# A change to a kernel

A Trainium2 kernel in raw Bass. Each change is traced through the code before it is run; then its result is given, and at the end why.

## The inputs

From the reference program:

~~~python
kernel_name = 'mk_vit_tower_d2_tok_img1024_r4_8de3d7'
~~~

The reference program's inputs, by name, type and shape:

~~~text
x: float32 [128, 3, 128, 128]
L0_tok_pixel_masks: float32 [4, 1, 168, 168]
L0_tok_conv_w: float32 [256, 3, 14, 14]
L0_tok_class_emb: float32 [256]
L0_tok_la_ln_q_g: float32 [256]
L0_tok_la_ln_q_b: float32 [256]
L0_tok_la_wq: float32 [256, 256]
L0_tok_la_ln_kv_g: float32 [256]
L0_tok_la_ln_kv_b: float32 [256]
L0_tok_la_wkv: float32 [256, 512]
L0_tok_la_proj_w: float32 [256, 256]
L0_tok_la_proj_b: float32 [256]
L0_tok_ga_ln_q_g: float32 [256]
L0_tok_ga_ln_q_b: float32 [256]
L0_tok_ga_wq: float32 [256, 256]
L0_tok_ga_ln_kv_g: float32 [256]
L0_tok_ga_ln_kv_b: float32 [256]
L0_tok_ga_wkv: float32 [256, 512]
L0_tok_ga_proj_w: float32 [256, 256]
L0_tok_ga_proj_b: float32 [256]
L0_tok_mod_w: float32 [256, 256]
L0_tok_mod_b: float32 [256]
L0_attn_Wq: float32 [256, 256]
L0_attn_bq: float32 [256]
L0_attn_Wk: float32 [256, 256]
L0_attn_bk: float32 [256]
L0_attn_Wv: float32 [256, 256]
L0_attn_bv: float32 [256]
L0_attn_Wo: float32 [256, 256]
L0_ffn_router_w: float32 [256, 8]
L0_ffn_w1: float32 [8, 256, 1024]
L0_ffn_b1: float32 [8, 1024]
L0_ffn_w2: float32 [8, 1024, 256]
L0_ffn_b2: float32 [8, 256]
L0_ffn_gamma: float32 [8, 256]
L0_ffn_beta: float32 [8, 256]
L1_attn_Wqkv: float32 [768, 256]
L1_attn_Wout: float32 [256, 256]
L1_ffn_base_W: float32 [256, 256]
L1_ffn_base_b: float32 [256]
L1_ffn_shared_A: float32 [16, 256]
L1_ffn_shared_B: float32 [256, 16]
L1_ffn_routed_A: float32 [6, 16, 256]
L1_ffn_routed_B: float32 [6, 256, 16]
L1_ffn_router_W: float32 [6, 256]
L1_ffn_router_b: float32 [6]
~~~

## The kernel

This version passes the check below. Parts that the changes do not touch are left out, as marked.

~~~python
from contextlib import ExitStack
import concourse.bass as bass
from concourse import mybir
ALU = mybir.AluOpType
ACT = mybir.ActivationFunctionType
AX = mybir.AxisListType.X
F32 = mybir.dt.float32
F32R = mybir.dt.float32r
U32 = mybir.dt.uint32
P = 128
C = 256
CH = C // P
# ... lines 13 to 21 left out
E, FF = 8, 1024
FC = FF // P
BT = 2
NB = T // BT
BW = BT * P
PIECES = 8
# ... lines 28 to 36 left out
def vision_tower(nc, d, out):
    ctx = ExitStack()
    with ctx:
        def sb(name, shape, dt=F32, scope=None):
            return (scope or ctx).enter_context(nc.sbuf_tensor(name, shape, dt))
        sems = {}
        def sem(name):
            if name not in sems:
                sems[name] = ctx.enter_context(nc.semaphore(name))
            return sems[name]
# ... lines 47 to 51 left out
        iota = sb("iota", [P, 8])
# ... lines 53 to 66 left out
        wkv_raw = sb("wkv_raw", [P, CH, 2 * C], F32, tok)
        wkv_hi = sb("wkv_hi", [P, CH, 2 * C], F32R, tok)
        wkv_lo = sb("wkv_lo", [P, CH, 2 * C], F32R, tok)
        xraw = sb("xraw", [P, NP, KC, P], F32, tok)
        x_hi = sb("x_hi", [P, NP, KC * P], F32R, tok)
        x_lo = sb("x_lo", [P, NP, KC * P], F32R, tok)
        pe_sb = sb("pe_sb", [P, NP * C], F32, tok)
        xn = sb("xn", [P, NP * C], F32, tok)
        xg_hi = sb("xg_hi", [P, 2, C], F32R, tok)
        xg_lo = sb("xg_lo", [P, 2, C], F32R, tok)
        kv_sb = sb("kv_sb", [P, NP + 1, 2 * C], F32, tok)
        prod = sb("prod", [P, (NP + 1) * C], F32, tok)
        vprod = sb("vprod", [P, (NP + 1) * C], F32, tok)
        red = sb("red", [P, C], F32, tok)
        redn = sb("redn", [P, C], F32, tok)
        red_sum = sb("red_sum", [P, C], F32, tok)
        redT = sb("redT", [P, C], F32, tok)
        q_sb = sb("q_sb", [P, C], F32, tok)
        g_q = red_sum
        sc = sb("sc", [P, (NP + 1) * H8], F32, tok)
        smax = sb("smax", [P, H8], F32, tok)
        pr = sb("pr", [P, NP * H8], F32, tok)
        den = sb("den", [P, H8], F32, tok)
        rden = sb("rden", [P, H8], F32, tok)
        attn = sb("attn", [P, (NP + 1) * H8], F32, tok)
        agg = sb("agg", [P, C], F32, tok)
        aggT = sb("aggT", [P, C], F32, tok)
        local = sb("local", [P, NW * C], F32, tok)
        w_q = sb("w_q", [P, CH, C], F32, tok)
        w_proj = sb("w_proj", [P, CH, C], F32, tok)
        w_mod = sb("w_mod", [P, CH, C], F32, tok)
        w_gq = sb("w_gq", [P, CH, C], F32, tok)
        w_gkv = sb("w_gkv", [P, CH, 2 * C], F32, tok)
        w_gproj = sb("w_gproj", [P, CH, C], F32, tok)
        vecs = sb("vecs", [P, 2 * len(VECS)], F32, tok)
        rows = sb("rows", [P, len(ROWS) * C], F32, tok)
        localT = sb("localT", [P, 2, C], F32, tok)
        gnT = wc_raw[:, 0:2, :]
        tok.close()
        w_raw = sb("w_raw", [P, 4 * CH * FF])
        w1raw = [w_raw[:, i * CH * FF:(i + 1) * CH * FF] for i in range(2)]
        w2raw = [w_raw[:, (2 + i) * CH * FF:(3 + i) * CH * FF] for i in range(2)]
        s_slot = [w_raw[:, 2 * C + i * T * C:2 * C + (i + 1) * T * C] for i in range(3)]
        a_w = [sb(f"a_w{i}", [P, CH, QKV]) for i in range(2)]
        a_wo = [sb(f"a_wo{i}", [P, CH, C]) for i in range(2)]
        att = ExitStack()
        a_bias = sb("a_bias", [64, QKV], F32, att)
        bias_r = sb("bias_r", [64, QKV], F32R, att)
        a_xn = sb("a_xn", [P, 2, C], F32, att)
        a_xT = sb("a_xT", [P, 2, C], F32, att)
        a_qkv = sb("a_qkv", [P, T, QKV], F32, att)
        a_s = sb("a_s", [P, T * T * H16], F32, att)
        a_prod = sb("a_prod", [P, 4, T * C], F32, att)
        g_kv = a_prod[:, 0:2, :].rearrange("p a b -> p (a b)")[:, 0:NW * 2 * C]\
            .rearrange("p (n c) -> p n c", n=NW)
        a_p = sb("a_p", [P, T * T * H16], F32, att)
        a_max = sb("a_max", [P, T * H16], F32, att)
        a_den = sb("a_den", [P, T * H16], F32, att)
        a_rden = sb("a_rden", [P, T * H16], F32, att)
        a_o = sb("a_o", [P, T * C], F32, att)
# ... lines 127 to 136 stand in the diff
        xT_lo = sb("xT_lo", [P, CH, T * P], F32R, moe)
        gel = sb("gel", [P, 2, BW], F32, moe)
        hid_hi = sb("hid_hi", [P, FC, BW], F32R, moe)
        hid_lo = sb("hid_lo", [P, FC, BW], F32R, moe)
        b1 = [sb(f"b1_{i}", [P, FC], F32, moe) for i in range(2)]
        b2 = [sb(f"b2_{i}", [P, C], F32, moe) for i in range(2)]
        gam = [sb(f"gam{i}", [P, C], F32, moe) for i in range(2)]
        beta = sb("beta", [E, C], F32, moe)
        w_rt = sb("w_rt", [P, CH, E], F32, moe)
        lg = sb("lg", [P, T, E], F32, moe)
        top = sb("top", [P, T, 8], F32, moe)
        topi = sb("topi", [P, T, 8], U32, moe)
# ... lines 149 to 154 stand in the diff
        gates = sb("gates", [P, T, E], F32, moe)
        gat_e = sb("gat_e", [P, E * T], F32, moe)
        gT = sb("gT", [E, T, P], F32, moe)
        xb = sb("xb", [P, BT * C], F32, moe)
        res = sb("res", [P, BT * C], F32, moe)
        nr = sb("nr", [P, 2, BT * C], F32, moe)
        gm = sb("gm", [P, BT * C], F32, moe)
        bst = sb("bst", [P, BT, 6], F32, moe)
        bmv = sb("bmv", [P, BT, 2], F32, moe)
# ... lines 164 to 169 stand in the diff
        z_b = sb("z_b", [LOW, C], F32, lora)
        z_base = sb("z_base", [P, CH, C], F32, lora)
        z_rows = sb("z_rows", [P, C + E6], F32, lora)
        z_xn = sb("z_xn", [P, 2, C], F32, lora)
        z_xT = sb("z_xT", [P, T, C], F32, lora)
        z = sb("z", [P, T, ZW], F32, lora)
        z_s = sb("z_s", [P, T, LOW], F32, lora)
        z_l = sb("z_l", [P, T, E6], F32, lora)
        z_max = sb("z_max", [P, T], F32, lora)
        z_p = sb("z_p", [P, T, E6], F32, lora)
        z_g = sb("z_g", [P, T, 8], F32, lora)
        z_top = sb("z_top", [P, T, 8], F32, lora)
        z_topi = sb("z_topi", [P, T, 8], U32, lora)
        z_topf = sb("z_topf", [P, T, 2], F32, lora)
        z_tw = sb("z_tw", [P, T, 2], F32, lora)
        z_sum = sb("z_sum", [P, T], F32, lora)
        z_rec = sb("z_rec", [P, T], F32, lora)
        z_hot = sb("z_hot", [P, 2, T, E6], F32, lora)
        z_sw = sb("z_sw", [P, T, E6], F32, lora)
        z_sT = sb("z_sT", [P, 2, P], F32, lora)
        z_o = sb("z_o", [P, T, C], F32, lora)
        lora.close()
        block = ctx.enter_context(nc.Block())
        def phase(eng, n):
            eng.drain().then_inc(sem("phase_ended"), 1)
            eng.wait_ge(sem("phase_ended"), 5 * n)
        def mm3(pe, dst, a, b, start, stop):
            pe.matmul(dst, a[0], b[0], start=start, stop=False)
            pe.matmul(dst, a[0], b[1], start=False, stop=False)
            return pe.matmul(dst, a[1], b[0], start=False, stop=stop)
        def mm_rows(pe, dst, aT, w, a, b):
            for c in range(CH):
                last = pe.matmul(dst, aT[:, c * P:(c + 1) * P], w[:, c, a:b], start=(c == 0), stop=(c == CH - 1))
            return last
        def turn(pe, dst, src):
            for c in range(CH):
                last = pe.transpose(dst[:, c * P:(c + 1) * P], src[:, c * P:(c + 1) * P], ident[:, :])
            return last
        class Chain:
            def __init__(self, eng, name):
                self.eng, self.sem, self.n = eng, sem(name), 0
            def __call__(self, ins):
                ins.then_inc(self.sem, 1)
                self.n += 1
                self.eng.wait_ge(self.sem, self.n)
        SET = {"class": 1, "attention 0": 2, "experts": 1, "attention 1": 0, "low rank": 1}
        BEFORE = {"class": 0, "attention 0": 0, "experts": 1, "attention 1": NW, "low rank": 2}
        BATCHES = [("class", 0, NW), ("attention 0", 0, NW - 1), ("class", NW, T), ("attention 0", NW - 1, NW), ("attention 0", NW, T),
                   ("experts", 0, T), ("attention 1", 0, T), ("low rank", 0, T)]
        def batch_of(which, part):
            n = [i for i, b in enumerate(BATCHES) if b[0] == which][part]
            return (NW + n,) + BATCHES[n][1:] + (SET[which],)
        def inverse_std(pool, n, a=0, b=T, i=0):
            pool.wait_ge(sem("var_made"), n + 1)
            pool.tensor_tensor(rstd[i][:, a:b], veps[i][:, a:b], mhalf[:, a:b], ALU.pow).then_inc(sem("rstd_made"), 1)
        def shift_of(dve, n, a=0, b=T, i=0):
            dve.wait_ge(sem("rstd_made"), n + 1)
            dve.scalar_tensor_tensor(out=nmr[i][:, a:b], in0=mv[i][:, a:b, 0], scalar=-1.0, in1=rstd[i][:, a:b],
                                     op0=ALU.mult, op1=ALU.mult).then_inc(sem("nmr_made"), 1)
        def tile_stats(dve, which, t, src):
# ... lines 230 to 234 left out
        def add_eps(dve, which, part):
            n, a, b, i = batch_of(which, part)
            dve.wait_ge(sem(f"aggr_made{i}"), T * BEFORE[which] + b)
            dve.tensor_scalar(veps[i][:, a:b], mv[i][:, a:b, 1], 1e-5, None, ALU.add).then_inc(sem("var_made"), 1)
        def end_stats(dve, which, part=0):
            add_eps(dve, which, part)
            shift_of(dve, *batch_of(which, part))
        def normalized_scales(act, which, part=0):
            act.wait_ge(sem("nmr_made"), batch_of(which, part)[0] + 1)
# ... lines 244 to 453 left out
        def token_out(dve, n, b=1):
# ... lines 455 to 457 left out
            tile_stats(dve, "attention 0", n, h_at(n))
# ... lines 459 to 521 left out
        def round_dve(dve, n, first, last):
# ... lines 523 to 529 left out
            for k in range(NP):
# ... lines 531 to 533 left out
                if not last and k == 5:
                    shift_of(dve, n + 1)
# ... lines 536 to 616 left out
        def act_end(act):
# ... lines 618 to 626 left out
                    act.wait_ge(sem("q_done"), NW + 1)
                    act.activation(g_q[:, :], bank(4), ACT.Copy, scale=C ** -0.5).then_inc(sem("q_made"), 1)
                if s >= 2:
                    copy_gkv(act, s - 1)
                if s == 2:
                    exponent(act, NW - 1)
                if s == 6:
                    copy_aggT(act, NW - 1)
            copy_gkv(act, NW - 1)
            normalized_scales(act, "attention 0", 0)
            norm_x(act, 0, 0)
            norm_x(act, 0, 1)
            for t in range(NW):
                copy_xT(act, 0, t)
                if t == 0:
                    normalized_scales(act, "class", 1)
                    norm_g(act, NW)
                if t + 2 == NW - 1:
                    normalized_scales(act, "attention 0", 1)
                if t + 2 < NW:
                    norm_x(act, 0, t + 2)
                if t:
                    copy_qkv(act, 0, t - 1)
                if t == 1:
                    affine_g(act, NW)
                if t == 2:
                    copy_gkv(act, NW)
                if t == 3:
                    exponent(act, NW)
                if t == 6:
                    copy_aggT(act, NW)
            copy_qkv(act, 0, NW - 1)
            normalized_scales(act, "attention 0", 2)
            norm_x(act, 0, NW)
            copy_xT(act, 0, NW)
            copy_qkv(act, 0, NW)
        def pool_end(pool):
            inverse_std(pool, *batch_of("class", 0))
            inverse_std(pool, *batch_of("attention 0", 0))
            value_prod(pool, NW - 1)
            inverse_std(pool, *batch_of("class", 1))
            pool_scores(pool, 0, 0, 2)
            inverse_std(pool, *batch_of("attention 0", 1))
            value_prod(pool, NW)
            pool_scores(pool, 0, 2, 5)
            inverse_std(pool, *batch_of("attention 0", 2))
            pool_scores(pool, 0, 5, T)
        def dve_end(dve, link):
            add_eps(dve, "class", 0)
            copy_localT(dve, NW - 2)
            shift_of(dve, *batch_of("class", 0))
            score(dve, NW - 1)
            token_out(dve, NW - 2)
            add_eps(dve, "attention 0", 0)
            weigh(dve, NW - 1)
            shift_of(dve, *batch_of("attention 0", 0))
            split_bias(dve)
            aggregate(dve, NW - 1)
            add_local(dve, NW - 1)
            local_stats(dve, NW - 1)
# ... lines 687 to 699 stand in the diff
            dve_scores(dve, link, 0, 3)
            dve.wait_ge(sem("cls_bias"), 1)
            dve.wait_ge(sem("proj_done"), NW + 1)
            dve.tensor_tensor(h_at(NW), bank(7), redT[:, :], ALU.add).then_inc(sem("patch_made"), 1)
            dve.wait_ge(sem("patch_made"), NW + 1)
            tile_stats(dve, "attention 0", NW, h_at(NW))
            add_eps(dve, "attention 0", 2)
            dve_scores(dve, link, 0, 4)
            shift_of(dve, *batch_of("attention 0", 2))
            for t in range(5, T + 1):
                dve_scores(dve, link, 0, t)
        ENDS = {"qkv_made": 2 * T, "s_made": 2, "exp_made": 2, "p_made": 2}
        HALF = T // 2
        VALUES_ON_POOL = (0, 2, 5, 8)
        SUMS_ON_DVE = (1, 3, 6, 9)
        def seen(layer, name, count):
            return count + layer * ENDS.get(name, T)
        def keys(layer, t):
            return T if layer == 0 else t + 1
        def score_jobs(layer, t):
            jobs = [("row", t + 1, t % 3 == 2 if layer == 0 else t % 2 == 1)]
            if layer == 0 and t:
                jobs.append(("column", t, True))
            return jobs
        def pool_jobs(layer):
            return [(t, kind, n) for t in range(T) for kind, n, pooled in score_jobs(layer, t) if pooled]
        def of_query(x, t, n):
            return x[:, t * T * H16:(t * T + n) * H16]
        def score_products(eng, kind, t, n, slot):
            first, second = (C, 0) if kind == "row" else (0, C)
            return eng.tensor_tensor(slot[:, 0:n * C].rearrange("p (s c) -> p s c", s=n), a_qkv[:, 0:n, first:first + C],
                                     a_qkv[:, t, second:second + C].unsqueeze(1).broadcast_to([P, n, C]), ALU.mult)
        def score_place(kind, t, n):
            s4 = a_s[:, :].rearrange("p (t s h) -> p t s h", t=T, s=T)
            return s4[:, t, 0:n, :] if kind == "row" else s4[:, 0:n, t, :]
        def value_products(eng, layer, t, slot):
            n = keys(layer, t)
            return eng.tensor_tensor(slot[:, 0:n * C].rearrange("p (s h d) -> p s h d", s=n, d=D16),
                                     a_qkv[:, 0:n, 2 * C:3 * C].rearrange("p s (h d) -> p s h d", d=D16),
                                     of_query(a_p, t, n).rearrange("p (s h) -> p s h", s=n).unsqueeze(3)
                                     .broadcast_to([P, n, H16, D16]), ALU.mult)
        VALUES_ON_DVE = [t for t in range(T) if t not in VALUES_ON_POOL]
        def value_slot(t):
            if t in VALUES_ON_POOL:
                return a_prod[:, 2 + VALUES_ON_POOL.index(t) % 2, :]
            return a_prod[:, VALUES_ON_DVE.index(t) % 2, :]
        def wait_value_slot(eng, layer, t):
            mine = VALUES_ON_POOL if t in VALUES_ON_POOL else VALUES_ON_DVE
            i = mine.index(t)
            if i >= 2:
                eng.wait_ge(sem("a_o_turned"), seen(layer, "o_turned", mine[i - 2] + 1))
        def pool_scores(pool, layer, first, last):
            before = len(pool_jobs(0)) * layer
            for i, (t, kind, n) in enumerate(pool_jobs(layer)):
                if first <= t < last:
                    pool.wait_ge(sem("a_qkv_made"), seen(layer, "qkv_made", 2 * t + 1))
                    if i >= 2:
                        pool.wait_ge(sem("a_pool_prod_used"), before + i - 1)
                    score_products(pool, kind, t, n, s_slot[1 + i % 2]).then_inc(sem("a_pool_prod_made"), 1)
        def pool_attention(pool, layer):
            if layer == 1:
                inverse_std(pool, *batch_of("attention 1", 0))
                pool_scores(pool, layer, 0, T)
            for t in VALUES_ON_POOL:
                if t in (VALUES_ON_POOL[0], VALUES_ON_POOL[2]):
# ... lines 765 to 770 stand in the diff
                pe.wait_ge(sem("ones_made"), 5)
                pe.wait_ge(sem("bias_split"), 2)
            turn_x(pe, layer, 0)
        def turn_x(pe, layer, t):
            pe.wait_ge(sem("a_xn_made"), seen(layer, "xn_made", t + 1))
            if t >= 2:
                pe.wait_ge(sem("a_xT_made"), seen(layer, "xT_made", t - 1))
            turn(pe, bank(t % 2), a_xn[:, t % 2, :]).then_inc(sem("a_turned"), 1)
        def project_tile(pe, layer, t, turn_next):
            if turn_next:
                turn_x(pe, layer, t + 1)
            pe.wait_ge(sem("a_xT_made"), seen(layer, "xT_made", t + 1))
            if t >= 2:
                pe.wait_ge(sem("a_qkv_made"), seen(layer, "qkv_made", 2 * (t - 1)))
            for dst, a, b in ((bank(2 + t % 2, 0, 2 * C), 0, 2 * C), (bank(4 + t % 2), 2 * C, 3 * C)):
                if layer == 0:
                    pe.matmul(dst, pick[:, :], bias_r[:, a:b], start=True, stop=False)
                for c in range(CH):
                    last = pe.matmul(dst, a_xT[:, t % 2, c * P:(c + 1) * P], a_w[layer][:, c, a:b],
                                     start=(layer == 1 and c == 0), stop=(c == CH - 1))
            last.then_inc(sem("a_qkv_done"), 1)
        def pe_attention(pe, layer):
            wo = a_wo[layer]
            def turn_o(t):
                if t >= 2:
                    pe.wait_ge(sem("a_oT_made"), seen(layer, "oT_made", t - 1))
                if t in SUMS_ON_DVE:
                    pe.wait_ge(sem("a_o_made"), len(SUMS_ON_DVE) * layer + SUMS_ON_DVE.index(t) + 1)
                    turn(pe, bank(t % 2), a_o[:, t * C:(t + 1) * C]).then_inc(sem("a_o_turned"), 1)
                    return
                if t in VALUES_ON_POOL:
                    pe.wait_ge(sem("a_pool_values_made"), len(VALUES_ON_POOL) * layer + VALUES_ON_POOL.index(t) + 1)
                else:
                    summed = [q for q in VALUES_ON_DVE if q not in SUMS_ON_DVE]
                    pe.wait_ge(sem("a_dve_values_made"), len(summed) * layer + summed.index(t) + 1)
                ns = keys(layer, t)
                for c in range(CH):
                    for k in range(ns):
                        last = pe.matmul(bank(t % 2, c * P, (c + 1) * P), value_slot(t)[:, k * C + c * P:k * C + (c + 1) * P],
                                         ident[:, :], start=(k == 0), stop=(k == ns - 1))
                last.then_inc(sem("a_o_turned"), 1)
            if layer == 1:
                pe_start_attention(pe, layer)
                for t in range(T):
                    project_tile(pe, layer, t, t + 1 < T)
            def project_o(t):
                pe.wait_ge(sem("a_oT_made"), seen(layer, "oT_made", t + 1))
                if t >= 2:
                    pe.wait_ge(sem("a_h_made"), seen(layer, "h_made", t - 1))
                mm_rows(pe, bank(6 + t % 2), a_oT[:, t % 2, :], wo, 0, C).then_inc(sem("a_o_done"), 1)
            for t in range(T):
                turn_o(t)
                if t:
                    project_o(t - 1)
            project_o(T - 1)
        def norm_x(act, layer, t):
            if t >= 2:
                act.wait_ge(sem("a_turned"), seen(layer, "turned", t - 1))
            normalize(act, a_xn[:, t % 2, :], h_at(t), t, SET[f"attention {layer}"]).then_inc(sem("a_xn_made"), 1)
        def copy_xT(act, layer, t):
            act.wait_ge(sem("a_turned"), seen(layer, "turned", t + 1))
            if t >= 2:
                act.wait_ge(sem("a_qkv_done"), seen(layer, "qkv_done", t - 1))
            act.activation(a_xT[:, t % 2, :], bank(t % 2), ACT.Copy).then_inc(sem("a_xT_made"), 1)
        def copy_qkv(act, layer, t):
            act.wait_ge(sem("a_qkv_done"), seen(layer, "qkv_done", t + 1))
            act.activation(a_qkv[:, t, 0:2 * C], bank(2 + t % 2, 0, 2 * C), ACT.Copy).then_inc(sem("a_qkv_made"), 1)
            act.activation(a_qkv[:, t, 2 * C:3 * C], bank(4 + t % 2), ACT.Copy).then_inc(sem("a_qkv_made"), 1)
        def act_attention(act, layer):
            if layer == 1:
                normalized_scales(act, "attention 1")
                norm_x(act, 1, 0)
                norm_x(act, 1, 1)
                for t in range(T):
                    copy_xT(act, 1, t)
                    if t + 2 < T:
                        norm_x(act, 1, t + 2)
                    if t:
                        copy_qkv(act, 1, t - 1)
                copy_qkv(act, 1, T - 1)
            for g in range(2):
                part = slice(g * HALF * T * H16, (g + 1) * HALF * T * H16)
                act.wait_ge(sem("a_s_made"), seen(layer, "s_made", g + 1))
                act.activation(a_p[:, part], a_s[:, part], ACT.Exp, scale=D16 ** -0.5).then_inc(sem("a_exp_made"), 1)
            for t in range(T):
                act.wait_ge(sem("a_o_turned"), seen(layer, "o_turned", t + 1))
# ... lines 857 to 862 stand in the diff
            dve.wait_ge(sem("bias_split"), 1)
            dve.tensor_tensor(bias_r[32:64, :], a_bias[32:64, :], bias_r[32:64, :], ALU.subtract)\
               .then_inc(sem("bias_split"), 1)
        def clip(dve, link, layer, kind, t, n):
            if layer == 1:
                st = score_place(kind, t, n)
                link(dve.tensor_scalar(st, st, -40.0, 40.0, ALU.max, ALU.min))
        def add_up(dve, kind, t, n, slot):
            return dve.tensor_reduce(score_place(kind, t, n), slot[:, 0:n * C].rearrange(
                "p (s h d) -> p s h d", s=n, d=D16), AX, ALU.add)
        def dve_scores(dve, link, layer, t):
            if t < T:
                dve.wait_ge(sem("a_qkv_made"), seen(layer, "qkv_made", 2 * t + 1))
                for kind, n, on_pool in score_jobs(layer, t):
                    if not on_pool:
                        link(score_products(dve, kind, t, n, s_slot[0]))
                        link(add_up(dve, kind, t, n, s_slot[0]))
                        clip(dve, link, layer, kind, t, n)
            before = len(pool_jobs(0)) * layer
            for i, (at, kind, n) in enumerate(pool_jobs(layer)):
                if at == t - 1:
                    dve.wait_ge(sem("a_pool_prod_made"), before + i + 1)
                    add_up(dve, kind, at, n, s_slot[1 + i % 2]).then_inc(sem("a_pool_prod_used"), 1)
                    dve.wait_ge(sem("a_pool_prod_used"), before + i + 1)
                    clip(dve, link, layer, kind, at, n)
        def dve_attention(dve, layer, link):
            if layer == 1:
                end_stats(dve, "attention 1")
                link(dve.memset(a_s[:, :], NEG4))
                for t in range(T + 1):
                    dve_scores(dve, link, 1, t)
            s4 = a_s[:, :].rearrange("p (t s h) -> p t s h", t=T, s=T)
            p4 = a_p[:, :].rearrange("p (t s h) -> p t s h", t=T, s=T)
            if layer == 0:
                link(dve.memset(s4[:, 0, T - 1, :], NEG4))
                link(dve.memset(s4[:, T - 1, 0, :], NEG4))
            def half(x, g):
                return x[:, g * HALF * H16:(g + 1) * HALF * H16].rearrange("p (t h) -> p t h", t=HALF)
            def over_s(x, g):
                return half(x, g).unsqueeze(2).broadcast_to([P, HALF, T, H16])
            for g in range(2):
                s_g = s4[:, g * HALF:(g + 1) * HALF]
                link(dve.tensor_reduce(half(a_max, g), s_g.rearrange("p t s h -> p t h s"), AX, ALU.max))
                dve.tensor_tensor(s_g, s_g, over_s(a_max, g), ALU.subtract).then_inc(sem("a_s_made"), 1)
            for g in range(2):
                p_g = p4[:, g * HALF:(g + 1) * HALF]
                dve.wait_ge(sem("a_exp_made"), seen(layer, "exp_made", g + 1))
                link(dve.tensor_reduce(half(a_den, g), p_g.rearrange("p t s h -> p t h s"), AX, ALU.add))
                link(dve.reciprocal(half(a_rden, g), half(a_den, g)))
                dve.tensor_tensor(p_g, p_g, over_s(a_rden, g), ALU.mult).then_inc(sem("a_p_made"), 1)
            dve.wait_ge(sem("a_p_made"), seen(layer, "p_made", 2))
            added = 0
            for t in VALUES_ON_DVE:
                wait_value_slot(dve, layer, t)
                ins = value_products(dve, layer, t, value_slot(t))
                if t in SUMS_ON_DVE:
                    link(ins)
                    dve.tensor_reduce(a_o[:, t * C:(t + 1) * C],
                                      value_slot(t)[:, 0:keys(layer, t) * C].rearrange("p (s c) -> p c s", c=C), AX, ALU.add)\
                       .then_inc(sem("a_o_made"), 1)
# ... lines 923 to 942 left out
        def spread(dve, link, tf, w, hots, dst, n):
            for j in range(2):
                link(dve.tensor_tensor(hots[:, j], iota[:, 0:n].unsqueeze(1).broadcast_to([P, T, n]),
# ... lines 946 to 948 left out
        STEPS = 2 * NB * FC
        LAG = 2
        START = {"gelu_made": 2, "hid_made": 2, "down_made": FC, "res_made": 2, "gm_made": 2}
        def made(name, count):
            return count + START.get(name, 0)
        def where(j):
            par, r = divmod(j, NB * FC)
            b, fc = divmod(r, FC)
            return par, b, fc, par * NB + b
        def pe_experts(pe):
# ... lines 959 to 975 left out
                pe.wait_ge(sem("gates_made"), 1)
                if t:
                    pe.wait_ge(sem("gT_made"), t)
                pe.transpose(bank(6, 0, P)[0:E, :], gates[:, t, :], ident[:, :]).then_inc(sem("g_turned"), 1)
            def times_beta(t):
                pe.wait_ge(sem("gT_made"), t + 1)
                if t:
                    pe.wait_ge(sem("beta_added"), t)
                pe.matmul(bank(7), gT[:, t, :], beta[:, :], start=True, stop=True).then_inc(sem("beta_done"), 1)
            def up(ep, j):
                par, b, fc, blk = where(j)
                if b == 0 and fc == 0:
                    pe.wait_ge(sem("w_lo_made"), PIECES * (2 * ep + par + 1))
                pe.wait_ge(sem("gelu_made"), made("gelu_made", STEPS * ep + j - 1))
                for c in range(CH):
                    at = c * FF + fc * P
                    last = mm3(pe, bank(fc % 2), (w1_hi[par][:, at:at + P], w1_lo[par][:, at:at + P]),
                               (xT_hi[:, c, b * BW:(b + 1) * BW], xT_lo[:, c, b * BW:(b + 1) * BW]), c == 0, c == CH - 1)
                last.then_inc(sem("up_done"), 1)
            def down(ep, j):
                par, b, fc, blk = where(j)
                pe.wait_ge(sem("hid_made"), made("hid_made", STEPS * ep + j + 1))
                if fc == 0:
                    pe.wait_ge(sem("res_made"), made("res_made", 2 * NB * ep + blk - 1))
                for u in range(BT):
                    last = mm3(pe, pair[1 + blk % 2][:, u, 0:C],
                               (hid_hi[:, fc, u * P:(u + 1) * P], hid_lo[:, fc, u * P:(u + 1) * P]),
                               (w2_hi[par][:, fc * C:(fc + 1) * C], w2_lo[par][:, fc * C:(fc + 1) * C]),
                               fc == 0, fc == FC - 1)
                last.then_inc(sem("down_made"), 1)
            def experts(ep):
                for j in range(STEPS):
                    par, b, fc, blk = where(j)
                    up(ep, j)
                    if j >= LAG:
                        down(ep, j - LAG)
                    if ep == 0 and par == 0 and 3 <= fc < 3 + 2 * BT:
                        (turn_gates if fc % 2 else times_beta)(BT * b + (fc - 3) // 2)
                for j in range(STEPS - LAG, STEPS):
                    down(ep, j)
            for ep in range(E // 2):
                experts(ep)
        def load_expert(sp, e):
            rows_of = slice(e * P, (e + 1) * P)
            sp.dma_start(w1raw[e % 2][:, :], d["w1"][rows_of, :]).then_inc(sem(f"w_loaded{e % 2}"), 16)
            sp.dma_start(w2raw[e % 2][:, :], d["w2"][rows_of, :]).then_inc(sem(f"w_loaded{e % 2}"), 16)
        def load_vectors(sp, e):
            par = e % 2
            sp.dma_start(b1[par][:, :], d["b1"][:, e * FC:(e + 1) * FC]).then_inc(sem(f"v_loaded{par}"), 16)
            for dst, name in ((b2, "b2"), (gam, "gamma")):
                sp.dma_start(dst[par][:, :], d[name][:, e * C:(e + 1) * C].broadcast_to([P, C]))\
                  .then_inc(sem(f"v_loaded{par}"), 16)
        def piece(j):
            r = j % (NB * FC)
            return r // 4 if r % 4 == 2 and r // 4 < PIECES else None
        def weight_piece(par, i):
            n = CH * FF * 2 // PIECES
            a = (i % 4) * n
            return [x[par][:, a:a + n] for x in ((w1raw, w1_hi, w1_lo) if i < 4 else (w2raw, w2_hi, w2_lo))]
        def split_w_hi(act, ep, par, i):
# ... lines 1036 to 1047 stand in the diff
            act.sem_inc(sem("gelu_made"), START["gelu_made"])
            normalized_scales(act, "experts")
            def norm(t):
                normalize(act, x2[:, t * C:(t + 1) * C], h_at(t), t, 1).then_inc(sem("x2_made"), 1)
            norm(0)
            norm(1)
            for t in range(T):
                if t + 2 < T:
# ... lines 1056 to 1065 stand in the diff
            def experts(ep, end):
                for j in range(STEPS):
                    par, b, fc, blk = where(j)
                    g = STEPS * ep + j
                    if b == 0 and fc == 0:
                        act.wait_ge(sem(f"v_loaded{par}"), 48 * (ep + 1))
                    act.wait_ge(sem("hid_made"), made("hid_made", g - 1))
                    act.wait_ge(sem("up_done"), g + 1)
                    act.activation(gel[:, fc % 2, :], bank(fc % 2), ACT.Gelu,
                                   bias=b1[par][:, fc:fc + 1]).then_inc(sem("gelu_made"), 1)
                    if ep == 0 and par == 0 and fc in (3, 5):
                        copy_gT(BT * b + (fc - 3) // 2)
                    if piece(j) is not None and not (end and par == 1):
                        split_w_hi(act, ep + par, 1 - par, piece(j))
            for ep in range(E // 2):
                experts(ep, ep == E // 2 - 1)
# ... lines 1082 to 1089 stand in the diff
                if b == 0:
                    pool.wait_ge(sem(f"v_loaded{par}"), 48 * (ep + 1))
                pool.wait_ge(sem("res_made"), made("res_made", 2 * NB * ep + blk))
                pool.tensor_tensor(xb[:, :].rearrange("p (u c) -> p u c", u=BT),
                                   x2[:, b * BT * C:(b + 1) * BT * C].rearrange("p (u c) -> p u c", u=BT),
                                   b2[par][:, :].unsqueeze(1).broadcast_to([P, BT, C]), ALU.add)\
                    .then_inc(sem("xb_made"), 1)
            def block_scale(ep, blk):
                pool.wait_ge(sem("bvar_made"), 2 * NB * ep + blk + 1)
                pool.tensor_tensor(brs[:, :], bve[:, :], mhalf[:, 0:BT], ALU.pow).then_inc(sem("brstd_made"), 1)
            def block_output(ep, blk):
                par, b = divmod(blk, NB)
                n = 2 * NB * ep + blk
                pool.wait_ge(sem("nr_made"), BT * (n + 1))
                pool.tensor_tensor(gm[:, :].rearrange("p (u c) -> p u c", u=BT),
                                   nr[:, blk % 2, :].rearrange("p (u c) -> p u c", u=BT),
                                   gam[par][:, :].unsqueeze(1).broadcast_to([P, BT, C]), ALU.mult)\
                    .then_inc(sem("gm_made"), 1)
                pool.wait_ge(sem("gm_made"), made("gm_made", n + 1))
                if ep == 0 and par == 0:
                    pool.wait_ge(sem("beta_added"), BT * (b + 1))
                pool.tensor_tensor(h_at(BT * b, BT), h_at(BT * b, BT), gm[:, :], ALU.add).then_inc(sem("y_added"), 1)
                pool.wait_ge(sem("y_added"), n + 1)
            def experts(ep, end):
                for blk in range(2 * NB):
                    par = blk // NB
                    todo = [piece(j) for j in range(blk * FC, (blk + 1) * FC) if piece(j) is not None]
                    if end and par == 1:
                        todo = []
                    if blk == 0:
                        block_input(ep, 0)
                    else:
                        block_scale(ep, blk - 1)
                        block_input(ep, blk)
                        block_output(ep, blk - 1)
                    for i in todo:
                        split_w_lo(pool, ep + par, 1 - par, i)
                block_scale(ep, 2 * NB - 1)
                block_output(ep, 2 * NB - 1)
            for ep in range(E // 2):
                experts(ep, ep == E // 2 - 1)
        def dve_experts(dve):
            link = Chain(dve, "moe_link")
            end_stats(dve, "experts")
            for name in ("hid_made", "res_made", "down_made"):
                dve.sem_inc(sem(name), START[name])
            for t in range(T):
                dve.wait_ge(sem("x2T_made"), t + 1)
                src = x2T[:, t, :].rearrange("p (c b) -> p c b", c=CH)
                at = slice(t * P, (t + 1) * P)
                dve.tensor_copy(xT_hi[:, :, at], src).then_inc(sem("xT_split"), 1)
                dve.wait_ge(sem("xT_split"), 2 * t + 1)
                dve.tensor_tensor(xT_lo[:, :, at], src, xT_hi[:, :, at], ALU.subtract).then_inc(sem("xT_split"), 1)
                dve.wait_ge(sem("lg_done"), t + 1)
                dve.tensor_copy(lg[:, t, :], bank(2 + t % 2, 0, E)).then_inc(sem("lg_made"), 1)
            dve.wait_ge(sem("lg_made"), T)
            top_two(dve, link, lg, top, topi, topf, T)
            dve.tensor_tensor(tw[:, :, :], top[:, :, 0:2], top[:, :, 0:1].broadcast_to([P, T, 2]), ALU.subtract)\
               .then_inc(sem("tw_made"), 1)
            dve.wait_ge(sem("te_made"), 1)
            link(dve.tensor_reduce(tsum[:, :], te[:, :, :], AX, ALU.add))
            link(dve.reciprocal(trec[:, :], tsum[:, :]))
            link(dve.tensor_tensor(tw[:, :, :], te[:, :, :], trec[:, :].unsqueeze(2).broadcast_to([P, T, 2]), ALU.mult))
# ... lines 1153 to 1155 left out
            def split_hidden(ep, j):
                par, b, fc, blk = where(j)
                g = STEPS * ep + j
                dve.wait_ge(sem("down_made"), made("down_made", g + 1 - FC))
                dve.wait_ge(sem("gelu_made"), made("gelu_made", g + 1))
# ... lines 1161 to 1164 left out
            def block_stats(ep, blk):
                n = 2 * NB * ep + blk
                dve.wait_ge(sem("xb_made"), n + 1)
                dve.wait_ge(sem("down_made"), made("down_made", FC * (n + 1)))
                dve.tensor_tensor(res[:, :].rearrange("p (u c) -> p u c", u=BT), pair[1 + blk % 2][:, :, 0:C],
                                  xb[:, :].rearrange("p (u c) -> p u c", u=BT), ALU.add).then_inc(sem("res_made"), 1)
                dve.wait_ge(sem("res_made"), made("res_made", n + 1))
# ... lines 1172 to 1179 left out
            def block_normalize(ep, blk):
                par, b = divmod(blk, NB)
                n = 2 * NB * ep + blk
# ... lines 1183 to 1186 left out
                dve.wait_ge(sem("gm_made"), made("gm_made", n - 1))
# ... lines 1188 to 1195 left out
            def finished(b):
                dve.wait_ge(sem("y_added"), NB * (E - 1) + b + 1)
                for t in range(BT * b, BT * b + BT):
                    tile_stats(dve, "attention 1", t, h_at(t))
            def experts(ep):
# ... lines 1201 to 1211 left out
                block_stats(ep, 2 * NB - 1)
                block_normalize(ep, 2 * NB - 1)
                if ep == E // 2 - 1:
                    for b in (NB - 2, NB - 1):
# ... lines 1216 to 1300 left out
        def _(sp):
# ... lines 1302 to 1330 left out
            for e in range(2, E):
                sp.wait_ge(sem("w_lo_made"), PIECES * (e - 1))
                load_expert(sp, e)
                sp.wait_ge(sem("y_added"), NB * (e - 1))
# ... lines 1335 to 1346 left out
        def _(pool):
# ... lines 1348 to 1353 left out
            pool.iota(iota[:, :], pattern=[[1, 8]], base=0, channel_multiplier=0,
# ... lines 1355 to 1374 left out
            inverse_std(pool, *batch_of("low rank", 0))
# ... lines 1376 to 1429 left out
        def _(dve):
# ... lines 1431 to 1452 left out
            shift_of(dve, 0)
# ... lines 1454 to 1472 left out
def kernel(**inputs):
# ... lines 1474 to 1482 left out
    arrays = {
# ... lines 1484 to 1496 left out
        "w1": a["L0_ffn_w1"].reshape(E, CH, P, FF).transpose(0, 2, 1, 3).reshape(E * P, CH * FF),
        "w2": a["L0_ffn_w2"].reshape(E, FC, P, C).transpose(0, 2, 1, 3).reshape(E * P, FC * C),
        "b1": a["L0_ffn_b1"].reshape(E * FC, P).T,
# ... lines 1500 to 1514 left out
~~~

## The check

Each version is built for the chip and then run in the instruction-level simulator with its race detector on. The run must end, and the outputs must be finite and agree with the reference within bounds. A version can fail by a data race, a semaphore race, a deadlock, NaN or inf, wrong values, a read of memory that it has not written, or a refusal by the build. The simulator fills memory that was never written with NaN and refuses most reads of bytes that still belong to an earlier tile. The race detector takes semaphore waits and drains, with what follows from them, as order. Queue order serves between TensorE's matmuls and transposes, except in the row-tile case below; on another engine it does not order a compute instruction's write after an earlier compute instruction's read, whatever the distance. It also counts as data races, when nothing orders them, two engines on one PSUM bank and 32-partition quadrant, reads included; two matmuls from different row tiles of one tiling mode into one bank and quadrant; and two Pool instructions in which different Q7 cores both read or both write the same 16 partitions, the cores being counted from each operand's start partition. A wait on an engine's compute instruction covers its earlier compute instructions. Most reads of SBUF or PSUM bytes last written under another tensor's name are refused, padding included.

## Change 1, to the kernel above

~~~diff
--- before.py
+++ after.py
@@ -127,10 +127,7 @@
         a_oT = sb("a_oT", [P, 2, C], F32, att)
         att.close()
         moe = ExitStack()
-        w1_hi = [sb(f"w1_hi{i}", [P, CH * FF], F32R, moe) for i in range(2)]
-        w1_lo = [sb(f"w1_lo{i}", [P, CH * FF], F32R, moe) for i in range(2)]
-        w2_hi = [sb(f"w2_hi{i}", [P, FC * C], F32R, moe) for i in range(2)]
-        w2_lo = [sb(f"w2_lo{i}", [P, FC * C], F32R, moe) for i in range(2)]
+        split_w = [sb("split_w1", [P, 4, CH * FF], F32R, moe)]
         x2 = sb("x2", [P, T * C], F32, moe)
         x2T = sb("x2T", [P, T, C], F32, moe)
         xT_hi = sb("xT_hi", [P, CH, T * P], F32R, moe)
@@ -149,6 +146,7 @@
         topf = sb("topf", [P, T, 2], F32, moe)
         tw = sb("tw", [P, T, 2], F32, moe)
         te = sb("te", [P, T, 2], F32, moe)
+        warm = sb("warm", [P, 2], F32, moe)
         tsum = sb("tsum", [P, T], F32, moe)
         trec = sb("trec", [P, T], F32, moe)
         hot = sb("hot", [P, 2, T, E], F32, moe)
@@ -164,6 +162,8 @@
         bve = sb("bve", [P, BT], F32, moe)
         brs = sb("brs", [P, BT], F32, moe)
         bsc = sb("bsc", [P, BT], F32, moe)
+        split_w.insert(0, sb("split_w0", [P, 4, CH * FF], F32R, moe))
+        w1_hi, w1_lo, w2_hi, w2_lo = ([split_w[i][:, j, :] for i in range(2)] for j in range(4))
         moe.close()
         lora = ExitStack()
         z_w = sb("z_w", [P, CH, ZW], F32, lora)
@@ -687,13 +687,13 @@
             add_eps(dve, "class", 1)
             shift_of(dve, *batch_of("class", 1))
             copy_localT(dve, NW - 1, 6)
-            for t in range(2):
-                dve_scores(dve, link, 0, t)
+            dve_scores(dve, link, 0, 0)
             token_out(dve, NW - 1, 7)
             add_eps(dve, "attention 0", 1)
             dve.tensor_tensor(redT[:, :], rows[:, 2 * C:3 * C], rows[:, 3 * C:4 * C], ALU.add).then_inc(sem("cls_bias"), 1)
+            dve_scores(dve, link, 0, 1)
+            shift_of(dve, *batch_of("attention 0", 1))
             score(dve, NW)
-            shift_of(dve, *batch_of("attention 0", 1))
             weigh(dve, NW)
             dve_scores(dve, link, 0, 2)
             aggregate(dve, NW)
@@ -765,6 +765,9 @@
                     pool.wait_ge(sem("a_p_made"), seen(layer, "p_made", 1 + t // HALF))
                 wait_value_slot(pool, layer, t)
                 value_products(pool, layer, t, value_slot(t)).then_inc(sem("a_pool_values_made"), 1)
+            if layer == 0:
+                for i in range(PIECES):
+                    split_w_lo(pool, 0, 0, i)
         def pe_start_attention(pe, layer):
             if layer == 0:
                 pe.wait_ge(sem("a_w_loaded"), 80)
@@ -857,6 +860,8 @@
                 if t >= 2:
                     act.wait_ge(sem("a_o_done"), seen(layer, "o_done", t - 1))
                 act.activation(a_oT[:, t % 2, :], bank(t % 2), ACT.Copy).then_inc(sem("a_oT_made"), 1)
+                if layer == 0 and t < PIECES:
+                    split_w_hi(act, 0, 0, t)
         def split_bias(dve):
             dve.wait_ge(sem("a_w_loaded"), 80)
             dve.tensor_copy(bias_r[:, :], a_bias[:, :]).then_inc(sem("bias_split"), 1)
@@ -1036,12 +1041,13 @@
             raw, hi, _ = weight_piece(par, i)
             if i == 0:
                 act.wait_ge(sem(f"w_loaded{par}"), 32 * (ep + 1))
-                act.wait_ge(sem("down_made"), made("down_made", NB * FC * (2 * ep + par - 1) if not isinstance(ep, int) or 2 * ep + par > 1 else 0))
+                if 2 * ep + par > 1:
+                    act.wait_ge(sem("down_made"), made("down_made", NB * FC * (2 * ep + par - 1)))
             act.activation(hi, raw, ACT.Copy).then_inc(sem("w_hi_made"), 1)
         def split_w_lo(pool, ep, par, i):
             raw, hi, lo = weight_piece(par, i)
-            if i == 0:
-                pool.wait_ge(sem("down_made"), made("down_made", NB * FC * (2 * ep + par - 1) if not isinstance(ep, int) or 2 * ep + par > 1 else 0))
+            if i == 0 and 2 * ep + par > 1:
+                pool.wait_ge(sem("down_made"), made("down_made", NB * FC * (2 * ep + par - 1)))
             pool.wait_ge(sem("w_hi_made"), PIECES * (2 * ep + par) + i + 1)
             pool.tensor_tensor(lo, raw, hi, ALU.subtract).then_inc(sem("w_lo_made"), 1)
         def act_experts(act):
@@ -1056,10 +1062,9 @@
                     norm(t + 2)
                 act.wait_ge(sem("x2_turned"), t + 1)
                 act.activation(x2T[:, t, :], bank(t % 2), ACT.Copy).then_inc(sem("x2T_made"), 1)
-            for i in range(PIECES):
-                split_w_hi(act, 0, 0, i)
             act.wait_ge(sem("tw_made"), 1)
             act.activation(te[:, :, :], tw[:, :, :], ACT.Exp).then_inc(sem("te_made"), 1)
+            act.activation(warm[:, :], iota[:, 0:2], ACT.Gelu).then_inc(sem("table_loaded"), 1)
             def copy_gT(t):
                 act.wait_ge(sem("g_turned"), t + 1)
                 act.activation(gT[:, t, :], bank(6, 0, P)[0:E, :], ACT.Copy).then_inc(sem("gT_made"), 1)
@@ -1082,8 +1087,6 @@
         def pool_experts(pool):
             inverse_std(pool, *batch_of("experts", 0))
             pool.sem_inc(sem("gm_made"), START["gm_made"])
-            for i in range(PIECES):
-                split_w_lo(pool, 0, 0, i)
             pool.wait_ge(sem("x2_made"), T)
             def block_input(ep, blk):
                 par, b = divmod(blk, NB)
~~~

### Trace

1. The hunks, in order.
 - Eight w1/w2 hi/lo tensors become `split_w1`, first in the `moe` scope, and `split_w0`, last. All other `moe` tensors move down.
 - `warm` is added, [P, 2].
 - In `dve_end`, `dve_scores(dve, link, 0, 1)` moves after `cls_bias`, and `shift_of` for attention 0 part 1 moves before `score(dve, NW)`.
 - Pool splits expert 0's lo pieces at the end of `pool_attention` for layer 0.
 - ACT splits expert 0's hi pieces inside the `a_oT` loop for layer 0.
 - Both split helpers drop the `down_made` wait for experts 0 and 1.
 - The old split blocks leave `act_experts` and `pool_experts`; a Gelu into `warm` enters, incrementing `table_loaded`.

2. Constants. `SUMS_ON_DVE` reaches 9, and `BATCHES` has a last part NW..T for which `dve_end` makes the statistics of one tile, NW. `NB = T // BT` needs T even. T = 10 and NW = 9 fit. CH = 2, FC = 8, C = 256, QKV = 768, H16 = D16 = 16.

3. Does `split_w0`, now written during attention 0, overlap live `att` bytes? The `att` total in bytes per partition:
 - `a_bias` and `bias_r` 6144; `a_xn` and `a_xT` 4096, to 10240.
 - `a_qkv` 30720, to 40960; `a_s` 6400, to 47360.
 - `a_prod` 40960, to 88320; `a_p` 6400, to 94720.
 - max, den and rden 1920, to 96640; `a_o` 10240, to 106880; `a_oT` 2048, to 108928.

 The `moe` tensors before `split_w0`:
 - `split_w1` 32768; `x2`, `x2T`, `xT_hi`, `xT_lo` 10240 each, to 73728.
 - `gel` 2048 and `hid_*` 16384, to 92160; `b1` 64, `b2` and `gam` 4096, to 96320.
 - `beta` to 97344; `w_rt` through `warm` to about 98616; `tsum` through `gat_e` to about 99976.
 - `gT` to 105096; `xb`, `res`, `nr`, `gm` 10240, to 115336; the small block tensors to about 115424.

 115424 is above 108928, so `split_w0` lies wholly past the attention tensors. The early writes meet no live `att` tensor.

4. Does the total grow? Eight tensors of 8192 bytes make 65536, and two of 32768 make 65536. Only `warm` is new, with 8 bytes of its own. Space closes.

5. What now overlaps that did not? `b1`, `b2`, `gam`, `beta` and `w_rt` used to begin at 124928, beyond `att`; they now begin at 92160, over `a_p`, the softmax tensors and `a_o`. A DMA that fills them before attention 0 ends would race. `load_vectors` for experts 2 and up follows `y_added`. The first loads are in the left-out lines 1302 to 1330, so their gate is not visible and no fault can be stated from it.

6. Computed tensors at their new offsets. `x2` at 32768..43008 lies over `a_qkv` and `a_s`. ACT writes it after `normalized_scales(act, "experts")`, which needs the statistics of all ten tiles, hence the end of attention 0. Those tiles need every `a_o_done`, and each projection follows its `a_oT_made` and `a_o_turned`. The value readers are then complete. `x2T`, `xT_*`, `hid_*` follow that chain. `split_w1` is first written in `experts(0)` at j = 2, later still.

7. ACT loop by hand. t = 0: wait `a_o_turned` 1, copy `a_oT`, then `split_w_hi(act, 0, 0, 0)` waits `w_loaded0` >= 32 and writes piece 0. t = 4 writes the first piece of w2. t = 7 writes piece 7; t = 8 and 9 split nothing. n = 2*1024*2/8 = 512, so four pieces cover 2048 columns of w1 and four cover w2. `w_hi_made` ends at 8.

8. Does the wait at t = 0 hang? It hangs only if the expert 0 load awaits something later in this loop, such as the end of attention. The raw bytes alias `s_slot` (floats 512..8192 of `w_raw`), which are free after the scores, so an early load is possible. The gate is in left-out lines; `w_loaded0` itself has the right count of two DMAs of 16.

9. Pool side. After the value products for t = 0, 2, 5, 8, Pool waits `w_hi_made` 1..8 and writes lo. ACT's first eight trips need `a_o_turned` up to 8, thus Pool values for 0, 2, 5, all issued earlier. Pool never waits for something behind itself. Later `PIECES * (2 * ep + par) + i + 1` starts at 9 for expert 1, which matches. PE's first `w_lo_made` wait is 8: matched.

10. Is the dropped `down_made` wait needed? For experts 0 and 1 the old wait was `made("down_made", 0)` = 8, only DVE's starting increment. Neither half has an earlier expert reader. Expert 1's writes follow ACT's `up_done` wait in `experts(0)`, and Pool's follow `w_hi_made`. For expert 2, 8 + 5*8*(2-1) = 48 is kept. No ordering between experts is lost.

11. Earlier bytes below `split_w0` may be `tok` bytes. ACT's first write follows `a_o_turned`, which follows `a_p_made` on DVE and so all scores; those follow the last QKV tile and the class token. PE, DVE and Pool work of the token phase lies behind these waits, and ACT's own copies were waited on by PE. Each byte PE later reads is written under the `split_w0` name.

12. Reordered DVE work: can it cycle? `dve_scores(0, 1)` waits `qkv_made` 3, given by ACT at t = 2. By then ACT has needed class part 1's scales, issued earlier on DVE. At t = 1 `dve_scores` handles pool jobs at t - 1 = 0, of which there are none, so no other engine needs its products yet. `token_out` moving ahead takes nothing from it.

13. `shift_of` for part 1 waits Pool's `rstd_made`. Pool first does `pool_scores(0, 0, 2)`: one job, the column at t = 1, no slot wait, and `qkv_made` 3. Then `inverse_std` comes before `value_prod(pool, NW)`, so it does not need `score(dve, NW)`. ACT's use comes at t + 2 = 8, t = 6. The batch order of `nmr_made` stays class 0, attention 0, class 1, attention 1st part. No cycle.

14. `warm`: ACT reads `iota[:, 0:2]` in SBUF, written whole by Pool at the start; ACT's many later waits on Pool results cover it. The output is SBUF F32, read by nobody, at bytes whose attention use is over. The Trainium skill on activation tables notes that the back end places loads, so the Gelu and the Exp before it stay legal. `table_loaded` gets an increment without a printed wait.

15. Build form: the generator unpacks four lists of two access patterns [P, 2048]; later two-index slices fit. F32R hi and lo keep their dtype. Operands stay SBUF, so Pool is within its memory.

16. Weighing. The printed lines give no fault. The riskiest access is the early hi write into `split_w0`; its offset of 115424 against 108928 closes it. The remaining risk is in the unseen DMA gates, for vectors now over `att` bytes (a race) and for expert 0's load (a hang). The forecast is a pass with that reserve.

Verdict before the run: it passes the check (chance of passing: 64 in 100).

### Result

The version passed the check.

## Why change 1 passed

A near version failed with a data race:

~~~text
RaceCondition: Single-core race (core 0)
WRITE(te) without proper synchronization with prior op READ(te) which is DVE instruction #718, but this WRITE is only synchronized with DVE instructions through #717.
Prior Instruction I-13325 : DVE TensorReduce wait:S[te_made]>=1 out=[dt.float32@tsum_set:[[10, 128], [1, 10]]] in=[dt.float32@te_set:[[20, 128], [2, 10], [1, 2]]] op=AluOpType.add axis=AxisListType.X  update:S[moe_link]++1
Current Instruction I-10656 : ACT Activation wait:S[te_made]>=1 out=[dt.float32@te_set:[[20, 128], [1, 2]]] in=[dt.float32@te_set:[[20, 128], [1, 2]], 0, 1, 0] func=ActivationFunctionType.Gelu  update:S[table_loaded]++1
~~~

From that version to this one:

~~~diff
--- before.py
+++ after.py
@@ -147,4 +147,5 @@
         tw = sb("tw", [P, T, 2], F32, moe)
         te = sb("te", [P, T, 2], F32, moe)
+        warm = sb("warm", [P, 2], F32, moe)
         tsum = sb("tsum", [P, T], F32, moe)
         trec = sb("trec", [P, T], F32, moe)
@@ -1064,6 +1065,5 @@
             act.wait_ge(sem("tw_made"), 1)
             act.activation(te[:, :, :], tw[:, :, :], ACT.Exp).then_inc(sem("te_made"), 1)
-            act.wait_ge(sem("te_made"), 1)
-            act.activation(te[:, 0, :], te[:, 0, :], ACT.Gelu).then_inc(sem("table_loaded"), 1)
+            act.activation(warm[:, :], iota[:, 0:2], ACT.Gelu).then_inc(sem("table_loaded"), 1)
             def copy_gT(t):
                 act.wait_ge(sem("g_turned"), t + 1)
~~~

The place that could most easily break is the added Gelu in `act_experts`, issued right after `act.activation(te[:, :, :], tw[:, :, :], ACT.Exp).then_inc(sem("te_made"), 1)`. That increment also releases DVE's `link(dve.tensor_reduce(tsum[:, :], te[:, :, :], AX, ALU.add))`.

In the near version the Gelu wrote `te[:, 0, :]` in place behind `act.wait_ge(sem("te_made"), 1)`. That wait orders the Gelu after ACT's own Exp and says nothing of DVE's read, which waits on the same value. The message names this pair: the ACT write of `te` against DVE instruction #718, with order only through #717. The rule comes from the message and the check: a write after another engine's read needs a wait that covers that read. Had the write landed first, `tsum` for tile 0 would have summed Gelu values (not run).

Here `act.activation(warm[:, :], iota[:, 0:2], ACT.Gelu)` writes `warm`, which no printed line reads, and does not touch `te`. `iota` is written early by Pool. ACT's `tw_made` wait follows DVE work that waited on Pool's `rstd_made`, so that write is covered. By the traced offsets `warm` lies over `a_o`, whose attention readers are finished by then.

The trace in hindsight. Step 14 decided it: the output is "read by nobody", the source `iota` is already ordered, and the bytes are past their attention use. It did not name the hazard that a write to `te` would have carried.

The recount agrees: 108928 against 115424, the wait of 48, and T = 10, which the message's `te_set` row of 20 and `tsum_set` row of 10 support.

Steps 5 and 8 rested on left-out DMA lines. The pass settles that those loads gave the detector no race and did not hang the simulator; it settles nothing about the chip.

To carry over. When a dummy activation is added behind a producer on the same engine, check that its output is not a buffer another engine reads on the same semaphore. A wait on the producer's own increment does not order the write after that read.
